# A change to a kernel

A Trainium2 kernel in raw Bass. Each change is traced through the code before it is run; then its result is given, and at the end why.

## The inputs

The reference program's inputs, by name, type and shape:

~~~text
x: float32 [2, 512, 128]
ctx_768: float32 [2, 32, 96]
L0_xattn_Wq: float32 [128, 128]
L0_xattn_bq: float32 [128]
L0_xattn_Wk: float32 [128, 96]
L0_xattn_bk: float32 [128]
L0_xattn_Wv: float32 [128, 96]
L0_xattn_bv: float32 [128]
L0_xattn_Wo: float32 [128, 128]
L0_xattn_bo: float32 [128]
L0_ffn_norm_scale: float32 [128]
L0_ffn_wg: float32 [128, 16]
L0_ffn_bg: float32 [16]
L0_ffn_w1: float32 [16, 128, 256]
L0_ffn_b1: float32 [16, 256]
L0_ffn_w2: float32 [16, 128, 128]
L0_ffn_b2: float32 [16, 128]
~~~

## The kernel

This version passes the check below.

~~~python
import concourse.bass as bass
from concourse import mybir
from contextlib import ExitStack
FP32 = mybir.dt.float32
FP32R = mybir.dt.float32r
BF16 = mybir.dt.bfloat16
U32 = mybir.dt.uint32
ALU = mybir.AluOpType
ACT = mybir.ActivationFunctionType
AX = mybir.AxisListType
B = 2
T = 4
P = 128
N = T * P
D = 128
C = 96
KV = 32
H = 16
HD = D // H
G = 4
HG = H // G
VW = HD + 1
E = 16
I = 128
K = 4
TOP = 8
SCALE = 1.0 / float(HD) ** 0.5
EPS = 1e-5
LIMIT = 7.0
ALPHA = 1.702
GELU_AT_LIMIT = LIMIT / (1.0 + 2.718281828459045 ** (-ALPHA * LIMIT))
PACK = {}
_at = 0
for _name, _n in (("wqT", D), ("woT", D), ("ident", P), ("wg", E), ("head_mask", H), ("group_mask", HG),
                  ("iota", E), ("bq", 1), ("norm_scale", 1)):
    PACK[_name] = (_at, _at + _n)
    _at += _n
PACK_COLS = _at
CTX = {"wkT": (0, D), "wvT": (D, 2 * D), "ctxT": (2 * D, 2 * D + B * KV)}
CTX_COLS = 2 * D + B * KV
W1 = 2 * I
Q = 4
QUADS = E // Q
def build(nc, x, pack, ctx, rows, b2, w1, w2, b1, out):
    gate_rows = nc.dram_tensor("gate_rows", (E, B, N), FP32).ap()
    st = ExitStack()
    with st:
        def sb(name, shape, dt=FP32):
            return st.enter_context(nc.sbuf_tensor(name, shape, dt))
        def sem(name):
            return st.enter_context(nc.semaphore(name))
        x_sb = sb("x_sb", [P, B, T, D])
        pk = sb("pk", [P, PACK_COLS])
        cx = sb("cx", [C + 1, CTX_COLS])
        row_sb = sb("row_sb", [P, D + E])
        b2_sb = sb("b2_sb", [E, D])
        w1_sb = sb("w1_sb", [D, E * W1])
        b1_sb = sb("b1_sb", [I, 2 * E])
        b1p = sb("b1p", [I, E])
        def par(name):
            return pk[:, PACK[name][0]:PACK[name][1]]
        def cpar(name):
            return cx[:, CTX[name][0]:CTX[name][1]]
        ident = par("ident")
        half = sb("half", [P, T])
        ctx4 = sb("ctx4", [C + 1, B, G, KV])
        KT = sb("KT", [D, B, KV])
        KBD = sb("KBD", [D, B, H, KV])
        VBD = sb("VBD", [P, B, G, HG, VW])
        xb = sb("xb", [P, B, T, D])
        stats = sb("stats", [P, B, T, 6])
        mv = sb("mv", [P, B, T, 2])
        ve = sb("ve", [P, B, T])
        rstd = sb("rstd", [P, B, T])
        xl = sb("xl", [P, B, T, D])
        xlT = sb("xlT", [D, B, N])
        qT = sb("qT", [D, B, N])
        mx = sb("mx", [P, B, T, H])
        sd = sb("sd", [P, B, T, H * KV])
        pr = sb("pr", [P, B, T, H * KV])
        pT = sb("pT", [P, B, T, G * P])
        rs = sb("rs", [P, B, T, H])
        on = sb("on", [P, B, T, D])
        oT = sb("oT", [D, B, N])
        x1 = sb("x1", [P, B, T, D])
        stats2 = sb("stats2", [P, B, T, 6])
        mv2 = sb("mv2", [P, B, T, 2])
        v2a = sb("v2a", [P, B, T])
        v2b = sb("v2b", [P, B, T])
        r12 = sb("r12", [P, B, T])
        r1 = sb("r1", [P, B, T])
        r1p = sb("r1p", [P, B, T])
        mr = sb("mr", [P, B, T])
        nmr = sb("nmr", [P, B, T])
        xn = sb("xn", [P, B, T, D])
        base = sb("base", [P, B, T, D])
        baseT = sb("baseT", [D, B, N])
        xh = sb("xh", [D, B, N], FP32R)
        xlo = sb("xlo", [D, B, N], FP32R)
        wgh = sb("wgh", [D, E], FP32R)
        wgl = sb("wgl", [D, E], FP32R)
        lg = sb("lg", [P, B, T, E])
        top = sb("top", [P, B, T, TOP])
        idx = sb("idx", [P, B, T, TOP], U32)
        idf = sb("idf", [P, B, T, K])
        td = sb("td", [P, B, T, K])
        te = sb("te", [P, B, T, K])
        ts = sb("ts", [P, B, T])
        tr = sb("tr", [P, B, T])
        gk = sb("gk", [P, B, T, K])
        oh = sb("oh", [P, B, T * K, E])
        og = sb("og", [P, B, T * K, E])
        gate = sb("gate", [P, B, T, E])
        gT = sb("gT", [E, B, N])
        w1h = [sb(f"w1h{s}", [D, W1], FP32R) for s in range(Q)]
        w1l = [sb(f"w1l{s}", [D, W1], FP32R) for s in range(Q)]
        w2s = [sb(f"w2s{s}", [I, D]) for s in range(Q)]
        gates_sb = [[sb(f"gates{b}{s}", [P, N]) for s in range(Q)] for b in range(B)]
        NS = 4
        ge = [sb(f"ge{s}", [I, N]) for s in range(NS)]
        bt = [sb(f"bt{s}", [I, N]) for s in range(NS)]
        pg = [sb(f"pg{s}", [I, N]) for s in range(NS)]
        sg = [sb(f"sg{s}", [I, N]) for s in range(NS)]
        o_sb = sb("o_sb", [D, B, N])
        warm = sb("warm", [P, N], BF16)
        bank = [st.enter_context(nc.psum_tensor(f"bank{i}", [P, N], FP32)) for i in range(8)]
        XT, QW = bank[0], bank[1]
        SC = bank[2:6]
        PT = bank[6:8]
        XNT = [bank[2], bank[6]]
        BST = [bank[3], bank[7]]
        LGP = [bank[4], bank[6]]
        GTP = [bank[5], bank[7]]
        ACC = bank[0:2]
        HB = bank[2:4]
        HA = bank[4:6]
        pk_in = sem("pk_in")
        x_in = [sem(f"x_in{b}") for b in range(B)]
        ctx_in = sem("ctx_in")
        rows_in = sem("rows_in")
        b1_in = sem("b1_in")
        b2_in = sem("b2_in")
        w1_in = [sem(f"w1_in{q}") for q in range(QUADS)]
        w2_in = [sem(f"w2_in{s}") for s in range(Q)]
        gates_in = [[sem(f"gates_in{b}{s}") for s in range(Q)] for b in range(B)]
        half_set = sem("half_set"); warm_set = sem("warm_set")
        ctx4_made = sem("ctx4_made"); kv_psum = sem("kv_psum"); kt_made = sem("kt_made")
        kbd_made = sem("kbd_made"); vbd_made = sem("vbd_made"); xb_made = sem("xb_made")
        stats_made = sem("stats_made"); mv_made = sem("mv_made"); ve_made = sem("ve_made")
        rstd_made = sem("rstd_made"); xl_made = sem("xl_made"); xlT_psum = sem("xlT_psum")
        xlT_made = sem("xlT_made"); q_psum = sem("q_psum"); q_made = sem("q_made")
        scores_psum = sem("scores_psum"); mx_made = sem("mx_made"); sd_made = sem("sd_made")
        pr_made = sem("pr_made"); pT_psum = sem("pT_psum"); pT_made = sem("pT_made"); pv_psum = sem("pv_psum")
        rs_made = sem("rs_made"); on_made = sem("on_made"); oT_psum = sem("oT_psum"); oT_made = sem("oT_made")
        wo_psum = sem("wo_psum"); x1_made = sem("x1_made"); stats2_made = sem("stats2_made")
        mv2_made = sem("mv2_made"); v2a_made = sem("v2a_made"); v2b_made = sem("v2b_made")
        r12_made = sem("r12_made"); r1_made = sem("r1_made"); mr_made = sem("mr_made"); nmr_made = sem("nmr_made")
        xn_made = sem("xn_made"); base_made = sem("base_made"); xnT_psum = sem("xnT_psum")
        baseT_psum = sem("baseT_psum"); baseT_made = sem("baseT_made")
        wgh_made = sem("wgh_made"); wgl_made = sem("wgl_made"); xh_made = sem("xh_made"); xlo_made = sem("xlo_made")
        lg_psum = sem("lg_psum"); lg_made = sem("lg_made"); top_made = sem("top_made"); idx_made = sem("idx_made")
        idf_made = sem("idf_made"); td_made = sem("td_made"); te_made = sem("te_made"); ts_made = sem("ts_made")
        tr_made = sem("tr_made"); gk_made = sem("gk_made"); oh_made = sem("oh_made"); og_made = sem("og_made")
        gate_made = sem("gate_made"); gT_psum = sem("gT_psum"); gT_made = sem("gT_made")
        gates_out = [sem(f"gates_out{b}") for b in range(B)]
        b1p_made = sem("b1p_made")
        first_w1h = sem("first_w1h"); first_w1l = sem("first_w1l")
        w1h_made = sem("w1h_made"); w1l_made = sem("w1l_made")
        hb_psum = sem("hb_psum"); ha_psum = sem("ha_psum")
        ge_made = sem("ge_made"); bt_made = sem("bt_made"); pg_made = sem("pg_made"); sg_made = sem("sg_made")
        down_done = sem("down_done"); o_made = sem("o_made")
        out_done = [sem(f"out_done{b}") for b in range(B)]
        def raw_w1(e):
            return w1_sb[:, bass.ds(e * W1, W1)]
        block = st.enter_context(nc.Block())
        @block.sync
        def _(sp):
            sp.dma_start(x_sb[:, 0], x[0].rearrange("(p t) c -> p t c", t=T)).then_inc(x_in[0], 16)
            sp.dma_start(x_sb[:, 1], x[1].rearrange("(p t) c -> p t c", t=T)).then_inc(x_in[1], 16)
            sp.dma_start(row_sb[:, 0:D], rows[0:D].partition_broadcast(P)).then_inc(rows_in, 16)
            sp.dma_start(row_sb[:, D:D + E], rows[D:D + E].partition_broadcast(P)).then_inc(rows_in, 16)
            for q in range(QUADS):
                sp.dma_start(w1_sb[:, q * Q * W1:(q + 1) * Q * W1],
                             w1[:, q * Q * W1:(q + 1) * Q * W1]).then_inc(w1_in[q], 16)
                if q == 0:
                    for s in range(Q):
                        sp.dma_start(w2s[s][:], w2[s]).then_inc(w2_in[s], 16)
                    sp.dma_start(b1_sb[:], b1).then_inc(b1_in, 16)
                    sp.dma_start(b2_sb[:], b2).then_inc(b2_in, 16)
            for b in range(B):
                sp.wait_ge(gT_made, b + 1)
                sp.dma_start(gate_rows[:, b], gT[:, b]).then_inc(gates_out[b], 16)
                sp.wait_ge(gates_out[b], 16)
                for s in range(Q):
                    sp.dma_start(gates_sb[b][s][:], gate_rows[s, b].partition_broadcast(P)
                                 ).then_inc(gates_in[b][s], 16)
            with sp.Fori(0, QUADS - 1) as q:
                for b in range(B):
                    for s in range(Q):
                        sp.wait_ge(pg_made, q * (B * Q) + (b * Q + s + 1))
                        sp.dma_start(gates_sb[b][s][:],
                                     gate_rows[bass.ds(q * Q + (Q + s), 1), b].partition_broadcast(P)
                                     ).then_inc(gates_in[b][s], 16)
                        if b == B - 1:
                            sp.wait_ge(down_done, q * (B * Q) + (b * Q + s + 1))
                            sp.dma_start(w2s[s][:], w2[bass.ds(q * Q + (Q + s), 1)].rearrange("a i d -> (a i) d")
                                         ).then_inc(w2_in[s], 16)
            for b in range(B):
                sp.wait_ge(o_made, b + 1)
                sp.dma_start(out[:, b], o_sb[:, b]).then_inc(out_done[b], 16)
            for b in range(B):
                sp.wait_ge(out_done[b], 16)
        @block.gpsimd
        def _(pool):
            nc.gpsimd.memset(half[:], -0.5).then_inc(half_set, 1)
            pool.wait_ge(half_set, 1)
            for b in range(B):
                pool.wait_ge(ve_made, b + 1)
                nc.gpsimd.tensor_tensor(rstd[:, b], ve[:, b], half[:], ALU.pow).then_inc(rstd_made, 1)
            pool.wait_ge(rows_in, 32)
            for b in range(B):
                pool.wait_ge(x_in[b], 16)
                nc.gpsimd.tensor_tensor(xb[:, b], x_sb[:, b],
                                        row_sb[:, 0:D].unsqueeze(1).to_broadcast([P, T, D]),
                                        ALU.add).then_inc(xb_made, 1)
            pool.wait_ge(pk_in, 16)
            nc.gpsimd.tensor_copy(wgh[:], par("wg")).then_inc(wgh_made, 1)
            pool.wait_ge(wgh_made, 1)
            nc.gpsimd.tensor_tensor(wgl[:], par("wg"), wgh[:].bitcast(FP32), ALU.subtract).then_inc(wgl_made, 1)
            pool.wait_ge(w1_in[0], 16)
            for s in range(Q):
                nc.gpsimd.tensor_copy(w1h[s][:], raw_w1(s)).then_inc(first_w1h, 1)
                pool.wait_ge(first_w1h, s + 1)
                nc.gpsimd.tensor_tensor(w1l[s][:], raw_w1(s), w1h[s][:].bitcast(FP32),
                                        ALU.subtract).then_inc(first_w1l, 1)
            pool.wait_ge(b1_in, 16)
            nc.gpsimd.tensor_scalar(b1p[:], b1_sb[:, E:2 * E], 1.0, None, ALU.add).then_inc(b1p_made, 1)
            for b in range(B):
                pool.wait_ge(v2b_made, b + 1)
                nc.gpsimd.tensor_tensor(r12[:, b], v2b[:, b], half[:], ALU.pow).then_inc(r12_made, 1)
                pool.wait_ge(v2a_made, b + 1)
                nc.gpsimd.tensor_tensor(r1[:, b], v2a[:, b], half[:], ALU.pow).then_inc(r1_made, 1)
                pool.wait_ge(r1_made, b + 1)
                nc.gpsimd.tensor_tensor(mr[:, b], mv2[:, b, :, 0], r1[:, b], ALU.mult).then_inc(mr_made, 1)
                nc.gpsimd.tensor_scalar(r1p[:, b], r1[:, b], 1.0, None, ALU.add).then_inc(nmr_made, 1)
                pool.wait_ge(mr_made, b + 1)
                nc.gpsimd.tensor_scalar(nmr[:, b], mr[:, b], -1.0, None, ALU.mult).then_inc(nmr_made, 1)
        @block.vector
        def _(dve):
            def moments(b):
                dve.wait_ge(x_in[b], 16)
                for t in range(T):
                    nc.vector.bn_stats(stats[:, b, t], x_sb[:, b, t]).then_inc(stats_made, 1)
                for t in range(T):
                    dve.wait_ge(stats_made, b * T + t + 1)
                    nc.vector.bn_aggr(mv[:, b, t], stats[:, b, t]).then_inc(mv_made, 1)
                dve.wait_ge(mv_made, T * (b + 1))
                nc.vector.tensor_scalar(ve[:, b], mv[:, b, :, 1], EPS, None, ALU.add).then_inc(ve_made, 1)
            def normalise(b):
                dve.wait_ge(rstd_made, b + 1)
                for t in range(T):
                    nc.vector.tensor_scalar(xl[:, b, t], x_sb[:, b, t], mv[:, b, t, 0:1], rstd[:, b, t:t + 1],
                                            ALU.subtract, ALU.mult).then_inc(xl_made, 1)
            def maximum(n):
                dve.wait_ge(scores_psum, n + 1)
                nc.vector.tensor_reduce(mx[:, n // T, n % T], SC[n % T][:].rearrange("p (h k) -> p h k", h=H),
                                        AX.X, ALU.max).then_inc(mx_made, 1)
            def less_maximum(n):
                dve.wait_ge(mx_made, n + 1)
                nc.vector.tensor_tensor(sd[:, n // T, n % T].rearrange("p (h k) -> p h k", h=H),
                                        SC[n % T][:].rearrange("p (h k) -> p h k", h=H),
                                        mx[:, n // T, n % T].unsqueeze(2).to_broadcast([P, H, KV]),
                                        ALU.subtract).then_inc(sd_made, 1)
            def one_over_sum(n):
                dve.wait_ge(pv_psum, n + 1)
                nc.vector.reciprocal(rs[:, n // T, n % T],
                                     PT[n % 2][:, 0:H * VW].rearrange("p (h d) -> p h d", h=H)[:, :, HD]
                                     ).then_inc(rs_made, 1)
            def divide(n):
                dve.wait_ge(rs_made, n + 1)
                nc.vector.tensor_tensor(on[:, n // T, n % T].rearrange("p (h d) -> p h d", h=H),
                                        PT[n % 2][:, 0:H * VW].rearrange("p (h d) -> p h d", h=H)[:, :, 0:HD],
                                        rs[:, n // T, n % T].unsqueeze(2).to_broadcast([P, H, HD]),
                                        ALU.mult).then_inc(on_made, 1)
            def residual(b):
                dve.wait_ge(wo_psum, b + 1)
                dve.wait_ge(xb_made, b + 1)
                nc.vector.tensor_tensor(x1[:, b], QW[:].rearrange("p (t c) -> p t c", t=T), xb[:, b],
                                        ALU.add).then_inc(x1_made, 1)
                dve.wait_ge(x1_made, b + 1)
                for t in range(T):
                    nc.vector.bn_stats(stats2[:, b, t], x1[:, b, t]).then_inc(stats2_made, 1)
                for t in range(T):
                    dve.wait_ge(stats2_made, b * T + t + 1)
                    nc.vector.bn_aggr(mv2[:, b, t], stats2[:, b, t]).then_inc(mv2_made, 1)
                dve.wait_ge(mv2_made, T * (b + 1))
                nc.vector.tensor_scalar(v2b[:, b], mv2[:, b, :, 1], 1.0 + EPS, EPS * EPS, ALU.mult,
                                        ALU.add).then_inc(v2b_made, 1)
                nc.vector.tensor_scalar(v2a[:, b], mv2[:, b, :, 1], EPS, None, ALU.add).then_inc(v2a_made, 1)
            def renormalise(b):
                dve.wait_ge(r12_made, b + 1)
                for t in range(T):
                    nc.vector.tensor_scalar(xn[:, b, t], x1[:, b, t], mv2[:, b, t, 0:1], r12[:, b, t:t + 1],
                                            ALU.subtract, ALU.mult).then_inc(xn_made, 1)
            def low_part(b):
                dve.wait_ge(xh_made, b + 1)
                nc.vector.scalar_tensor_tensor(xlo[:, b], XNT[b][:], par("norm_scale"), xh[:, b].bitcast(FP32),
                                               ALU.mult, ALU.subtract).then_inc(xlo_made, 1)
            def choose(b):
                dve.wait_ge(lg_psum, b + 1)
                nc.vector.tensor_tensor(lg[:, b], LGP[b][:, 0:T * E].rearrange("p (t e) -> p t e", t=T),
                                        row_sb[:, D:D + E].unsqueeze(1).to_broadcast([P, T, E]),
                                        ALU.add).then_inc(lg_made, 1)
                dve.wait_ge(lg_made, b + 1)
                for t in range(T):
                    nc.vector.max(top[:, b, t], lg[:, b, t]).then_inc(top_made, 1)
                dve.wait_ge(top_made, T * (b + 1))
                nc.vector.tensor_tensor(td[:, b], top[:, b, :, 0:K], top[:, b, :, 0:1].to_broadcast([P, T, K]),
                                        ALU.subtract).then_inc(td_made, 1)
                for t in range(T):
                    nc.vector.max_index(idx[:, b, t], top[:, b, t], lg[:, b, t]).then_inc(idx_made, 1)
                dve.wait_ge(idx_made, T * (b + 1))
                nc.vector.tensor_copy(idf[:, b], idx[:, b, :, 0:K]).then_inc(idf_made, 1)
                dve.wait_ge(te_made, b + 1)
                nc.vector.tensor_reduce(ts[:, b], te[:, b], AX.X, ALU.add).then_inc(ts_made, 1)
            def weigh(b):
                dve.wait_ge(idf_made, b + 1)
                nc.vector.tensor_tensor(oh[:, b], par("iota").unsqueeze(1).to_broadcast([P, T * K, E]),
                                        idf[:, b].rearrange("p t k -> p (t k)").unsqueeze(2)
                                        .to_broadcast([P, T * K, E]), ALU.is_equal).then_inc(oh_made, 1)
                dve.wait_ge(ts_made, b + 1)
                nc.vector.reciprocal(tr[:, b], ts[:, b]).then_inc(tr_made, 1)
                dve.wait_ge(tr_made, b + 1)
                nc.vector.tensor_tensor(gk[:, b], te[:, b], tr[:, b].unsqueeze(2).to_broadcast([P, T, K]),
                                        ALU.mult).then_inc(gk_made, 1)
                dve.wait_ge(gk_made, b + 1)
                dve.wait_ge(oh_made, b + 1)
                nc.vector.tensor_tensor(og[:, b], oh[:, b],
                                        gk[:, b].rearrange("p t k -> p (t k)").unsqueeze(2)
                                        .to_broadcast([P, T * K, E]), ALU.mult).then_inc(og_made, 1)
                dve.wait_ge(og_made, b + 1)
                nc.vector.tensor_reduce(gate[:, b], og[:, b].rearrange("p (t k) e -> p t e k", t=T),
                                        AX.X, ALU.add).then_inc(gate_made, 1)
            def upper(n, j, e):
                dve.wait_ge(hb_psum, n + 1)
                nc.vector.tensor_scalar(bt[j % NS][:], HB[j % 2][:], b1p[:, bass.ds(e, 1)], LIMIT + 1.0,
                                        ALU.add, ALU.min).then_inc(bt_made, 1)
            def gated(n, j, q):
                dve.wait_ge(bt_made, n + 1)
                dve.wait_ge(gates_in[j // Q][j % Q], q * 16 + 16)
                nc.vector.scalar_tensor_tensor(pg[j % NS][:], bt[j % NS][:], 1.0 - LIMIT, gates_sb[j // Q][j % Q][:],
                                               ALU.max, ALU.mult).then_inc(pg_made, 1)
            def product(n, j):
                dve.wait_ge(ge_made, n + 1)
                dve.wait_ge(pg_made, n + 1)
                nc.vector.scalar_tensor_tensor(sg[j % NS][:], ge[j % NS][:], GELU_AT_LIMIT, pg[j % NS][:],
                                               ALU.min, ALU.mult).then_inc(sg_made, 1)
            nc.vector.memset(warm[:], 0.0).then_inc(warm_set, 1)
            moments(0)
            dve.wait_ge(ctx_in, 16)
            nc.vector.tensor_copy(ctx4[:], cpar("ctxT").rearrange("c (b k) -> c b k", b=B).unsqueeze(2)
                                  .to_broadcast([C + 1, B, G, KV])).then_inc(ctx4_made, 1)
            normalise(0)
            moments(1)
            dve.wait_ge(kv_psum, 1)
            nc.vector.tensor_copy(KT[:], PT[0][:, 0:B * KV].rearrange("p (b k) -> p b k", b=B)).then_inc(kt_made, 1)
            dve.wait_ge(kt_made, 1)
            dve.wait_ge(pk_in, 16)
            for b in range(B):
                nc.vector.tensor_tensor(KBD[:, b], KT[:, b].unsqueeze(1).to_broadcast([D, H, KV]),
                                        par("head_mask").unsqueeze(2).to_broadcast([D, H, KV]),
                                        ALU.mult).then_inc(kbd_made, 1)
            normalise(1)
            dve.wait_ge(kv_psum, 2)
            for b in range(B):
                for g in range(G):
                    nc.vector.tensor_tensor(
                        VBD[:, b, g, :, 0:HD],
                        PT[1][:, b * D + g * 32:b * D + g * 32 + 32].rearrange("p (j d) -> p j d", d=HD),
                        par("group_mask").unsqueeze(2).to_broadcast([P, HG, HD]), ALU.mult).then_inc(vbd_made, 1)
                nc.vector.tensor_copy(VBD[:, b, :, :, HD], par("group_mask").unsqueeze(1)
                                      .to_broadcast([P, G, HG])).then_inc(vbd_made, 1)
            for n in range(B * T + 3):
                if n >= 3:
                    one_over_sum(n - 3)
                if n < B * T:
                    maximum(n)
                if n >= 3:
                    divide(n - 3)
                if 1 <= n <= B * T:
                    less_maximum(n - 1)
                if n == B * T:
                    residual(0)
            dve.wait_ge(rows_in, 32)
            renormalise(0)
            residual(1)
            low_part(0)
            choose(0)
            renormalise(1)
            weigh(0)
            dve.wait_ge(b1p_made, 1)
            upper(0, 0, 0)
            low_part(1)
            gated(0, 0, 0)
            upper(1, 1, 1)
            choose(1)
            product(0, 0)
            gated(1, 1, 0)
            weigh(1)
            for j in (2, 3):
                upper(j, j, j)
                product(j - 1, j - 1)
                gated(j, j, 0)
            def step(q, k):
                n, j = q * (B * Q) + (Q + k), (Q + k) % (B * Q)
                later = k // Q
                upper(n, j, q * Q + (Q * later + j % Q))
                product(n - 1, (j - 1) % (B * Q))
                gated(n, j, q + later)
            with dve.Fori(0, QUADS - 1) as q:
                for k in range(B * Q):
                    step(q, k)
                    if 1 <= k <= Q:
                        s = k - 1
                        dve.wait_ge(w1h_made, q * Q + (s + 1))
                        nc.vector.tensor_tensor(w1l[s][:], raw_w1(q * Q + (Q + s)), w1h[s][:].bitcast(FP32),
                                                ALU.subtract).then_inc(w1l_made, 1)
            for k in range(Q):
                step(QUADS - 1, k)
            product(B * E - 1, B * Q - 1)
            for b in range(B):
                dve.wait_ge(down_done, B * E - Q * (B - 1 - b))
                dve.wait_ge(baseT_made, b + 1)
                nc.vector.tensor_tensor(o_sb[:, b], ACC[b][:], baseT[:, b], ALU.add).then_inc(o_made, 1)
        @block.scalar
        def _(act):
            act.dma_start(cx[:], ctx).then_inc(ctx_in, 16)
            act.dma_start(pk[:], pack).then_inc(pk_in, 16)
            nc.scalar.preload_act_table(ACT.Exp)
            def query(b):
                act.wait_ge(xlT_psum, b + 1)
                nc.scalar.copy(xlT[:, b], XT[:]).then_inc(xlT_made, 1)
                act.wait_ge(q_psum, b + 1)
                nc.scalar.activation(qT[:, b], QW[:], ACT.Identity, bias=par("bq")).then_inc(q_made, 1)
            def exponential(n):
                act.wait_ge(sd_made, n + 1)
                nc.scalar.activation(pr[:, n // T, n % T], sd[:, n // T, n % T], ACT.Exp,
                                     scale=SCALE).then_inc(pr_made, 1)
            def out_of_psum(n):
                act.wait_ge(pT_psum, n + 1)
                nc.scalar.copy(pT[:, n // T, n % T], PT[n % 2][:]).then_inc(pT_made, 1)
            def output(b):
                act.wait_ge(oT_psum, b + 1)
                nc.scalar.copy(oT[:, b], XT[:]).then_inc(oT_made, 1)
            def bases(b):
                act.wait_ge(nmr_made, 2 * (b + 1))
                for t in range(T):
                    nc.scalar.activation(base[:, b, t], x1[:, b, t], ACT.Identity, bias=nmr[:, b, t:t + 1],
                                         scale=r1p[:, b, t:t + 1]).then_inc(base_made, 1)
            def high_part(b):
                act.wait_ge(xnT_psum, b + 1)
                nc.scalar.activation(xh[:, b], XNT[b][:], ACT.Copy, scale=par("norm_scale")).then_inc(xh_made, 1)
            def base_out(b):
                act.wait_ge(baseT_psum, b + 1)
                nc.scalar.copy(baseT[:, b], BST[b][:]).then_inc(baseT_made, 1)
            def choice(b):
                act.wait_ge(td_made, b + 1)
                nc.scalar.activation(te[:, b], td[:, b], ACT.Exp).then_inc(te_made, 1)
            def gates(b):
                act.wait_ge(gT_psum, b + 1)
                nc.scalar.copy(gT[:, b], GTP[b][0:E, :]).then_inc(gT_made, 1)
            def activate(n, j, e):
                act.wait_ge(ha_psum, n + 1)
                nc.scalar.activation(ge[j % NS][:], HA[j % 2][:], ACT.Gelu_apprx_sigmoid,
                                     bias=b1_sb[:, bass.ds(e, 1)]).then_inc(ge_made, 1)
            act.wait_ge(pk_in, 16)
            query(0)
            query(1)
            for n in range(B * T + 1):
                if n < B * T:
                    exponential(n)
                if n:
                    out_of_psum(n - 1)
                if n == B * T - 1:
                    output(0)
            output(1)
            high_part(0)
            bases(0)
            choice(0)
            base_out(0)
            high_part(1)
            gates(0)
            act.wait_ge(b1_in, 16)
            activate(0, 0, 0)
            choice(1)
            bases(1)
            base_out(1)
            gates(1)
            for j in range(1, Q):
                activate(j, j, j)
            def step(q, k):
                n, j = q * (B * Q) + (Q + k), (Q + k) % (B * Q)
                activate(n, j, q * Q + (Q * (k // Q) + j % Q))
            for q in range(1, QUADS):
                act.wait_ge(w1_in[q], 16)
            with act.Fori(0, QUADS - 1) as q:
                for k in range(B * Q):
                    step(q, k)
                    if k < Q:
                        nc.scalar.copy(w1h[k][:], raw_w1(q * Q + (Q + k))).then_inc(w1h_made, 1)
            for k in range(Q):
                step(QUADS - 1, k)
        @block.tensor
        def _(pe):
            def warm_up(count):
                for _ in range(count):
                    nc.tensor.matmul(SC[0][:], warm[:, 0:P], warm[:], start=True, stop=True)
            def project(b):
                for t in range(T):
                    pe.wait_ge(xl_made, b * T + t + 1)
                    if b and t == 0:
                        pe.wait_ge(xlT_made, b)
                    last = nc.tensor.transpose(XT[:, t * P:(t + 1) * P], xl[:, b, t], ident)
                last.then_inc(xlT_psum, 1)
            def queries(b):
                pe.wait_ge(xlT_made, b + 1)
                if b:
                    pe.wait_ge(q_made, b)
                nc.tensor.matmul(QW[:], par("wqT"), xlT[:, b], start=True, stop=True).then_inc(q_psum, 1)
            def scores(n):
                b, t = n // T, n % T
                if t == 0:
                    pe.wait_ge(q_made, b + 1)
                    pe.wait_ge(kbd_made, b + 1)
                if b:
                    pe.wait_ge(sd_made, n - T + 1)
                nc.tensor.matmul(SC[t][:], qT[:, b, t * P:(t + 1) * P], KBD[:, b].rearrange("p h k -> p (h k)"),
                                 start=True, stop=True).then_inc(scores_psum, 1)
            def transpose_probs(n):
                pe.wait_ge(pr_made, n + 1)
                if n >= 2:
                    pe.wait_ge(on_made, n - 1)
                for g in range(G):
                    last = nc.tensor.transpose(PT[n % 2][:, g * P:(g + 1) * P],
                                               pr[:, n // T, n % T, g * P:(g + 1) * P], ident)
                last.then_inc(pT_psum, 1)
            def values(n):
                pe.wait_ge(pT_made, n + 1)
                for g in range(G):
                    last = nc.tensor.matmul(PT[n % 2][:, g * HG * VW:(g + 1) * HG * VW],
                                            pT[:, n // T, n % T, g * P:(g + 1) * P],
                                            VBD[:, n // T, g].rearrange("p j d -> p (j d)"), start=True, stop=True)
                last.then_inc(pv_psum, 1)
            def transpose_output(b):
                for t in range(T):
                    pe.wait_ge(on_made, b * T + t + 1)
                    last = nc.tensor.transpose(XT[:, t * P:(t + 1) * P], on[:, b, t], ident)
                last.then_inc(oT_psum, 1)
            def combine(b):
                pe.wait_ge(oT_made, b + 1)
                if b:
                    pe.wait_ge(x1_made, b)
                for t in range(T):
                    last = nc.tensor.matmul(QW[:, t * P:(t + 1) * P], oT[:, b, t * P:(t + 1) * P], par("woT"),
                                            start=True, stop=True)
                last.then_inc(wo_psum, 1)
            def transpose_xn(b):
                for t in range(T):
                    pe.wait_ge(xn_made, b * T + t + 1)
                    last = nc.tensor.transpose(XNT[b][:, t * P:(t + 1) * P], xn[:, b, t], ident)
                last.then_inc(xnT_psum, 1)
            def transpose_base(b):
                pe.wait_ge(base_made, T * (b + 1))
                for t in range(T):
                    last = nc.tensor.transpose(BST[b][:, t * P:(t + 1) * P], base[:, b, t], ident)
                last.then_inc(baseT_psum, 1)
            def logits(b):
                pe.wait_ge(xh_made, b + 1)
                pe.wait_ge(xlo_made, b + 1)
                pe.wait_ge(wgl_made, 1)
                for t in range(T):
                    o, c = LGP[b][:, t * E:(t + 1) * E], slice(t * P, (t + 1) * P)
                    nc.tensor.matmul(o, xh[:, b, c], wgh[:], start=True, stop=False)
                    nc.tensor.matmul(o, xlo[:, b, c], wgh[:], start=False, stop=False)
                    last = nc.tensor.matmul(o, xh[:, b, c], wgl[:], start=False, stop=True)
                last.then_inc(lg_psum, 1)
            def transpose_gates(b):
                pe.wait_ge(gate_made, b + 1)
                if b:
                    pe.wait_ge(baseT_made, b + 1)
                for t in range(T):
                    last = nc.tensor.transpose(GTP[b][0:E, t * P:(t + 1) * P], gate[:, b, t], ident)
                last.then_inc(gT_psum, 1)
            def bias_term(b):
                pe.wait_ge(gT_made, b + 1)
                pe.wait_ge(b2_in, 16)
                nc.tensor.matmul(ACC[b][:], b2_sb[:], gT[:, b], start=True, stop=False, skip_group_check=True)
            def up(n, j):
                s, b = j % Q, j // Q
                for cols, dst, done, read in ((slice(I, 2 * I), HB[j % 2], hb_psum, bt_made),
                                              (slice(0, I), HA[j % 2], ha_psum, ge_made)):
                    if not isinstance(n, int) or n >= 2:
                        pe.wait_ge(read, n - 1)
                    nc.tensor.matmul(dst[:], w1h[s][:, cols], xh[:, b], start=True, stop=False)
                    nc.tensor.matmul(dst[:], w1h[s][:, cols], xlo[:, b], start=False, stop=False)
                    nc.tensor.matmul(dst[:], w1l[s][:, cols], xh[:, b], start=False, stop=True).then_inc(done, 1)
            def down(n, j, q, last=False):
                s, b = j % Q, j // Q
                pe.wait_ge(sg_made, n + 1)
                if b == 0:
                    pe.wait_ge(w2_in[s], q * 16 + 16)
                nc.tensor.matmul(ACC[b][:], w2s[s][:], sg[j % NS][:], start=False, stop=last,
                                 skip_group_check=True).then_inc(down_done, 1)
            pe.wait_ge(warm_set, 1)
            warm_up(5)
            pe.wait_ge(ctx_in, 16)
            pe.wait_ge(ctx4_made, 1)
            nc.tensor.matmul(PT[0][:, 0:B * KV], cpar("wkT"), cpar("ctxT"), start=True, stop=True).then_inc(kv_psum, 1)
            for b in range(B):
                last = nc.tensor.matmul(PT[1][:, b * D:(b + 1) * D], ctx4[:, b].rearrange("c g k -> c (g k)"),
                                        cpar("wvT"), start=True, stop=True)
            last.then_inc(kv_psum, 1)
            pe.wait_ge(pk_in, 16)
            project(0)
            queries(0)
            project(1)
            scores(0)
            scores(1)
            queries(1)
            pe.wait_ge(vbd_made, (G + 1) * B)
            for n in range(B * T + 1):
                if n < B * T:
                    transpose_probs(n)
                if n + 2 < B * T:
                    scores(n + 2)
                if n:
                    values(n - 1)
                if n == B * T - 2:
                    transpose_output(0)
                if n == B * T - 1:
                    combine(0)
            transpose_output(1)
            transpose_xn(0)
            combine(1)
            logits(0)
            transpose_base(0)
            transpose_xn(1)
            pe.wait_ge(lg_made, 1)
            pe.wait_ge(first_w1l, Q)
            pe.wait_ge(baseT_made, 1)
            transpose_gates(0)
            up(0, 0)
            logits(1)
            pe.wait_ge(x1_made, 2)
            bias_term(0)
            pe.wait_ge(gT_made, 1)
            up(1, 1)
            transpose_base(1)
            down(0, 0, 0)
            up(2, 2)
            transpose_gates(1)
            down(1, 1, 0)
            up(3, 3)
            bias_term(1)
            def step(q, k):
                n, j = q * (B * Q) + (Q + k), (Q + k) % (B * Q)
                if k >= Q:
                    pe.wait_ge(w1l_made, q * Q + (k - Q + 1))
                up(n, j)
                down(n - 2, (j - 2) % (B * Q), q + (1 if k - 2 >= Q else 0))
            with pe.Fori(0, QUADS - 1) as q:
                for k in range(B * Q):
                    step(q, k)
            for k in range(Q):
                step(QUADS - 1, k)
            for n in (B * E - 2, B * E - 1):
                down(n, n % (B * Q), QUADS - 1, last=True)
def kernel(x, ctx_768, L0_xattn_Wq, L0_xattn_bq, L0_xattn_Wk, L0_xattn_bk, L0_xattn_Wv, L0_xattn_bv,
           L0_xattn_Wo, L0_xattn_bo, L0_ffn_norm_scale, L0_ffn_wg, L0_ffn_bg, L0_ffn_w1, L0_ffn_b1,
           L0_ffn_w2, L0_ffn_b2):
    import numpy as np
    import concourse.bacc as bacc
    from concourse.bass_utils import run_bass_kernel_spmd
    a = [np.asarray(v) for v in (x, ctx_768, L0_xattn_Wq, L0_xattn_bq, L0_xattn_Wk, L0_xattn_bk, L0_xattn_Wv,
                                 L0_xattn_bv, L0_xattn_Wo, L0_xattn_bo, L0_ffn_norm_scale, L0_ffn_wg, L0_ffn_bg,
                                 L0_ffn_w1, L0_ffn_b1, L0_ffn_w2, L0_ffn_b2)]
    x, ctx, wq, bq, wk, bk, wv, bv, wo, bo, ns, wg, bg, w1, b1, w2, b2 = a
    f = np.float32
    p = np.arange(P)
    ident = np.eye(P, dtype=f)
    head_mask = (p[:, None] // HD == np.arange(H)[None]).astype(f)
    group_mask = (p[:, None] // KV == np.arange(HG)[None]).astype(f)
    iota = np.broadcast_to(np.arange(E, dtype=f), (P, E))
    pack = np.concatenate([wq.T, wo.T, ident, wg, head_mask, group_mask, iota, bq[:, None], ns[:, None]], axis=1)
    ctx_pack = np.concatenate([
        np.concatenate([wk.T, bk[None]], axis=0),
        np.concatenate([wv.T, bv[None]], axis=0),
        np.concatenate([ctx.reshape(B * KV, C).T, np.ones((1, B * KV), f)], axis=0)], axis=1)
    w1s = w1.reshape(E, D, I, 2).transpose(1, 0, 3, 2).reshape(D, E * W1)
    b1s = b1.reshape(E, I, 2).transpose(1, 2, 0).reshape(I, 2 * E)
    rows = np.concatenate([bo, bg])
    arrays = {"x": x, "pack": pack, "ctx": ctx_pack, "rows": rows, "b2": b2, "w1": w1s, "w2": w2,
              "b1": b1s}
    arrays = {k: np.ascontiguousarray(v) for k, v in arrays.items()}
    nc = bacc.Bacc("TRN2", target_bir_lowering=False, num_devices=1)
    args = [nc.dram_tensor(f"in_{k}", v.shape, mybir.dt.from_np(v.dtype), kind="ExternalInput").ap()
            for k, v in arrays.items()]
    out = nc.dram_tensor("out", (D, B, N), FP32, kind="ExternalOutput").ap()
    build(nc, *args, out)
    r = run_bass_kernel_spmd(nc, [{f"in_{k}": v for k, v in arrays.items()}], core_ids=[0])
    got = r.results[0]["out"]
    return np.ascontiguousarray(got.reshape(D, B, T, P).transpose(1, 3, 2, 0).reshape(B, N, D))
~~~

## The check

Each version is built for the chip and then run in the instruction-level simulator with its race detector on. The run must end, and the outputs must be finite and agree with the reference within bounds. A version can fail by a data race, a semaphore race, a deadlock, NaN or inf, wrong values, a read of memory that it has not written, or a refusal by the build. The simulator fills memory that was never written with NaN and refuses most reads of bytes that still belong to an earlier tile.

## Change 1, to the kernel above

~~~diff
--- before.py
+++ after.py
@@ -23,6 +23,7 @@
 E = 16
 I = 128
 K = 4
+LAG = 4
 TOP = 8
 SCALE = 1.0 / float(HD) ** 0.5
 EPS = 1e-5
@@ -127,10 +128,10 @@
         XT, QW = bank[0], bank[1]
         SC = bank[2:6]
         PT = bank[6:8]
-        XNT = [bank[2], bank[6]]
-        BST = [bank[3], bank[7]]
-        LGP = [bank[4], bank[6]]
-        GTP = [bank[5], bank[7]]
+        XNT = [bank[2], bank[7]]
+        LGP = [bank[3], bank[6]]
+        GTP = [bank[6], bank[6]]
+        BST = [bank[6], bank[7]]
         ACC = bank[0:2]
         HB = bank[2:4]
         HA = bank[4:6]
@@ -321,9 +322,9 @@
                     nc.vector.max_index(idx[:, b, t], top[:, b, t], lg[:, b, t]).then_inc(idx_made, 1)
                 dve.wait_ge(idx_made, T * (b + 1))
                 nc.vector.tensor_copy(idf[:, b], idx[:, b, :, 0:K]).then_inc(idf_made, 1)
+            def weigh(b):
                 dve.wait_ge(te_made, b + 1)
                 nc.vector.tensor_reduce(ts[:, b], te[:, b], AX.X, ALU.add).then_inc(ts_made, 1)
-            def weigh(b):
                 dve.wait_ge(idf_made, b + 1)
                 nc.vector.tensor_tensor(oh[:, b], par("iota").unsqueeze(1).to_broadcast([P, T * K, E]),
                                         idf[:, b].rearrange("p t k -> p (t k)").unsqueeze(2)
@@ -380,16 +381,16 @@
                         par("group_mask").unsqueeze(2).to_broadcast([P, HG, HD]), ALU.mult).then_inc(vbd_made, 1)
                 nc.vector.tensor_copy(VBD[:, b, :, :, HD], par("group_mask").unsqueeze(1)
                                       .to_broadcast([P, G, HG])).then_inc(vbd_made, 1)
-            for n in range(B * T + 3):
-                if n >= 3:
-                    one_over_sum(n - 3)
+            for n in range(B * T + LAG):
+                if n >= LAG:
+                    one_over_sum(n - LAG)
+                if 1 <= n <= B * T:
+                    less_maximum(n - 1)
+                if n >= LAG:
+                    divide(n - LAG)
                 if n < B * T:
                     maximum(n)
-                if n >= 3:
-                    divide(n - 3)
-                if 1 <= n <= B * T:
-                    less_maximum(n - 1)
-                if n == B * T:
+                if n == T + LAG + 1:
                     residual(0)
             dve.wait_ge(rows_in, 32)
             renormalise(0)
@@ -399,13 +400,13 @@
             renormalise(1)
             weigh(0)
             dve.wait_ge(b1p_made, 1)
+            low_part(1)
             upper(0, 0, 0)
-            low_part(1)
-            gated(0, 0, 0)
             upper(1, 1, 1)
             choose(1)
+            gated(0, 0, 0)
+            gated(1, 1, 0)
             product(0, 0)
-            gated(1, 1, 0)
             weigh(1)
             for j in (2, 3):
                 upper(j, j, j)
@@ -430,7 +431,7 @@
             product(B * E - 1, B * Q - 1)
             for b in range(B):
                 dve.wait_ge(down_done, B * E - Q * (B - 1 - b))
-                dve.wait_ge(baseT_made, b + 1)
+                dve.wait_ge(baseT_made, B)
                 nc.vector.tensor_tensor(o_sb[:, b], ACC[b][:], baseT[:, b], ALU.add).then_inc(o_made, 1)
         @block.scalar
         def _(act):
@@ -461,7 +462,7 @@
                 act.wait_ge(xnT_psum, b + 1)
                 nc.scalar.activation(xh[:, b], XNT[b][:], ACT.Copy, scale=par("norm_scale")).then_inc(xh_made, 1)
             def base_out(b):
-                act.wait_ge(baseT_psum, b + 1)
+                act.wait_ge(baseT_psum, B - b)
                 nc.scalar.copy(baseT[:, b], BST[b][:]).then_inc(baseT_made, 1)
             def choice(b):
                 act.wait_ge(td_made, b + 1)
@@ -485,19 +486,20 @@
                     output(0)
             output(1)
             high_part(0)
+            choice(0)
             bases(0)
-            choice(0)
-            base_out(0)
             high_part(1)
             gates(0)
             act.wait_ge(b1_in, 16)
             activate(0, 0, 0)
+            activate(1, 1, 1)
             choice(1)
             bases(1)
+            activate(2, 2, 2)
+            gates(1)
+            activate(3, 3, 3)
             base_out(1)
-            gates(1)
-            for j in range(1, Q):
-                activate(j, j, j)
+            base_out(0)
             def step(q, k):
                 n, j = q * (B * Q) + (Q + k), (Q + k) % (B * Q)
                 activate(n, j, q * Q + (Q * (k // Q) + j % Q))
@@ -571,6 +573,8 @@
                 last.then_inc(xnT_psum, 1)
             def transpose_base(b):
                 pe.wait_ge(base_made, T * (b + 1))
+                if b == 0:
+                    pe.wait_ge(gT_made, 2)
                 for t in range(T):
                     last = nc.tensor.transpose(BST[b][:, t * P:(t + 1) * P], base[:, b, t], ident)
                 last.then_inc(baseT_psum, 1)
@@ -578,6 +582,8 @@
                 pe.wait_ge(xh_made, b + 1)
                 pe.wait_ge(xlo_made, b + 1)
                 pe.wait_ge(wgl_made, 1)
+                if b:
+                    pe.wait_ge(gT_made, 1)
                 for t in range(T):
                     o, c = LGP[b][:, t * E:(t + 1) * E], slice(t * P, (t + 1) * P)
                     nc.tensor.matmul(o, xh[:, b, c], wgh[:], start=True, stop=False)
@@ -587,16 +593,20 @@
             def transpose_gates(b):
                 pe.wait_ge(gate_made, b + 1)
                 if b:
-                    pe.wait_ge(baseT_made, b + 1)
+                    pe.wait_ge(lg_made, 2)
                 for t in range(T):
                     last = nc.tensor.transpose(GTP[b][0:E, t * P:(t + 1) * P], gate[:, b, t], ident)
                 last.then_inc(gT_psum, 1)
             def bias_term(b):
                 pe.wait_ge(gT_made, b + 1)
                 pe.wait_ge(b2_in, 16)
+                pe.wait_ge(x1_made, 2)
                 nc.tensor.matmul(ACC[b][:], b2_sb[:], gT[:, b], start=True, stop=False, skip_group_check=True)
             def up(n, j):
                 s, b = j % Q, j // Q
+                if isinstance(n, int) and n < Q:
+                    pe.wait_ge(first_w1l, n + 1)
+                    pe.wait_ge(lg_made, 1)
                 for cols, dst, done, read in ((slice(I, 2 * I), HB[j % 2], hb_psum, bt_made),
                                               (slice(0, I), HA[j % 2], ha_psum, ge_made)):
                     if not isinstance(n, int) or n >= 2:
@@ -624,44 +634,38 @@
             project(0)
             queries(0)
             project(1)
-            scores(0)
-            scores(1)
-            queries(1)
             pe.wait_ge(vbd_made, (G + 1) * B)
-            for n in range(B * T + 1):
+            for n in range(B * T + 3):
+                if n == 2:
+                    queries(1)
                 if n < B * T:
-                    transpose_probs(n)
-                if n + 2 < B * T:
-                    scores(n + 2)
-                if n:
-                    values(n - 1)
-                if n == B * T - 2:
+                    scores(n)
+                if n >= 3:
+                    values(n - 3)
+                if 2 <= n < B * T + 2:
+                    transpose_probs(n - 2)
+                if n == T + LAG:
                     transpose_output(0)
-                if n == B * T - 1:
+                if n == T + LAG + 1:
                     combine(0)
             transpose_output(1)
             transpose_xn(0)
             combine(1)
             logits(0)
-            transpose_base(0)
+            up(0, 0)
             transpose_xn(1)
-            pe.wait_ge(lg_made, 1)
-            pe.wait_ge(first_w1l, Q)
-            pe.wait_ge(baseT_made, 1)
             transpose_gates(0)
-            up(0, 0)
+            up(1, 1)
             logits(1)
-            pe.wait_ge(x1_made, 2)
             bias_term(0)
-            pe.wait_ge(gT_made, 1)
-            up(1, 1)
-            transpose_base(1)
             down(0, 0, 0)
             up(2, 2)
             transpose_gates(1)
             down(1, 1, 0)
             up(3, 3)
+            transpose_base(1)
             bias_term(1)
+            transpose_base(0)
             def step(q, k):
                 n, j = q * (B * Q) + (Q + k), (Q + k) % (B * Q)
                 if k >= Q:
~~~

### Trace

1. Diff in order.
 - `LAG = 4` is new.
 - Banks: XNT becomes 2,7; LGP 3,6; GTP 6,6; BST 6,7.
 - The `te_made` wait and the `ts` reduce move from `choose` to the head of `weigh`.
 - DVE attention loop: 12 trips with divide lag 4, `less_maximum(n-1)` before `maximum(n)`, `residual(0)` at n=9.
 - DVE tail: `low_part(1)`, `upper(0)`, `upper(1)`, `choose(1)`, `gated(0)`, `gated(1)`, `product(0)`, `weigh(1)`. The final add waits `baseT_made` 2.
 - ACT: `base_out(b)` waits `baseT_psum` at `B - b`; `choice(0)` precedes `bases(0)`; activates 1 to 3 are spread out; `base_out(1)` precedes `base_out(0)`.
 - PE: new waits in `transpose_base(0)`, `logits(1)`, `transpose_gates(1)`, `bias_term` and `up`; a new attention loop of 11 trips; a new tail order.

2. PE attention, first trips. Does `queries(1)` at n=2 block ACT? ACT `query(1)` needs `q_psum` 2 before `exponential(0)`. PE trips 0 and 1 issue only scores(0) and scores(1), needing `q_made` 1 and `kbd_made` 1. At n=2 PE issues `queries(1)` (`xlT_made` 2, `q_made` 1), scores(2), then `transpose_probs(0)`, which needs `pr_made` 1. No wait points backwards.

3. The vbd wait. The count is (4+1)*2=10, and DVE makes five increments per b. That DVE code needs `kv_psum` 2 and `rstd_made` 2, both produced without the scores. PT[0]'s reader for KT finished before `kbd_made` 1, and PT[1]'s readers finished by `vbd_made` 10, so later transposes into PT are ordered.

4. Middle trip, PE n=5. scores(5) waits `sd_made` 2. values(2) waits `pT_made` 3; ACT's `out_of_psum(2)` follows `exponential(3)`, which needs `sd_made` 4, from DVE n=4. That trip first does `one_over_sum(0)`, `pv_psum` 1, from PE n=3. `transpose_probs(3)` waits `on_made` 2: DVE n=5 does `one_over_sum(1)` (`pv_psum` 2, PE n=4), `less_maximum(4)` (scores(4), PE n=4), then `divide(1)`. All these lie earlier on PE.

5. Bank safety in that loop. PT[n%2] is rewritten by `transpose_probs(n)` only after `on_made` n-1, meaning `divide(n-2)` is complete, and that divide waited `rs_made`. `values(n)` waits for ACT's read through `pT_made`. SC[t] is rewritten after `sd_made` n-3, and that subtraction itself waited for the maximum. Different engines never share a bank unordered here.

6. Last trips. PE n=8: values(5), transpose_probs(6), `transpose_output(0)` with `on_made` 4. ACT at n=7 runs `exponential(7)`, `out_of_psum(6)`, then `output(0)`; the probabilities it copies were transposed before `transpose_output(0)`. `exponential(7)` needs `sd_made` 8 from DVE n=8, behind `one_over_sum(4)`, `pv_psum` 5, PE n=7. PE n=9: values(6), transpose_probs(7) with `on_made` 6, `combine(0)` with `oT_made` 1. DVE n=9 performs `divide(5)` before `residual(0)`, which waits `wo_psum` 1. So `on_made` 6 is available before DVE stops there. PE n=10 gives values(7); DVE n=11 consumes it. The ranges match.

7. XT and QW. `transpose_output(0)` overwrites XT after `xlT_made` 2 (waited in `queries(1)`); `transpose_output(1)` follows `combine(0)`'s `oT_made` 1. `combine(0)` overwrites QW after scores(4) waited `q_made` 2. `combine(1)` waits `x1_made` 1.

8. PE tail to `up(0,0)`. Bank 2 holds XNT[0]; its readers are closed by `xh_made` 1 and `xlo_made` 1 in `logits(0)`. Bank 3 (LGP[0]) had SC[1], whose last subtraction preceded `pr_made` 6. `up(0,0)` writes banks 2 and 4 after `first_w1l` 1 and `lg_made` 1. Can `lg_made` stall? `choose(0)` needs only `lg_psum` 1, already issued. `up(1,1)` writes bank 3 after `lg_made` 1 and bank 5.

9. Bank 7: `transpose_xn(1)` overwrites PT[1] after `transpose_output(1)` waited `on_made` 8. DVE `renormalise(1)` follows `choose(0)`, which no longer waits for ACT. Then `low_part(1)` needs `xh_made` 2, from ACT after `choice(0)`, `bases(0)`; neither needs PE work that is later.

10. Bank 6 has four users. gates(0) transposes go in after `gate_made` 1, behind `on_made` 8. `logits(1)` follows `gT_made` 1, so ACT has read them. `transpose_gates(1)` waits `lg_made` 2, so DVE has read the logits. `transpose_base(0)` waits `gT_made` 2, so ACT `gates(1)` has read. Each hand-over has a completion wait. `logits(1)` starts every 16-column group with `start=True` and closes it before the next, so the bank-wide clearing of written bits that the Trainium skill's PSUM page describes harms no open sum.

11. The moved reduce. `weigh(0)` waits `te_made` 1; ACT `choice(0)` needs `td_made` 1 from `choose(0)`. For b=1, ACT `choice(1)` follows `activate(1)`, needing `ha_psum` 2, and PE issues `up(1,1)` before `logits(1)`. `ts_made` is still waited before the reciprocal.

12. Could the middle of the tail be circular? `upper(1)` needs `hb_psum` 2 (before `logits(1)`). `choose(1)` needs `lg_psum` 2, whose `xlo_made` 2 came earlier on DVE and `gT_made` 1 from ACT before `activate(0)`. `bias_term(0)` waits `x1_made` 2, so bank 1 is read. `down(0)` needs `sg_made` 1, reached after `gated(0)`, `gated(1)` with gates DMAs triggered by `gT_made` 1. `up(2)` needs `bt_made` 1, `ge_made` 1. `transpose_gates(1)` needs `weigh(1)`, which precedes `upper(2)`. `down(1)` needs product(1), after `upper(2)` with `hb_psum` 3: already issued. `up(3)` needs counts 2 and 2.

13. Reversed bases. PE's first is `transpose_base(1)`: `base_made` 8, bank 7, readers closed in `logits(1)`; it makes `baseT_psum` 1. ACT `base_out(1)` waits 2-1=1. `transpose_base(0)` makes 2; `base_out(0)` waits 2. ACT reaches `gates(1)` before either, after `activate(2)` with `ha_psum` 3. `activate(3)` needs `up(3)`, also before the bases. `baseT_made` no longer names b by count, but DVE waits for 2, covering both.

14. Entry to the dynamic loop. `up(4)` waits `bt_made` 3 and `ge_made` 3; weights 0 to 3 were each waited by `first_w1l` n+1 in the four static calls. The `isinstance(n, int)` test skips register expressions. `activate(4)` reuses ge[0]: `ha_psum` 5 follows PE's `down(1)`, so product(0) had finished. product(4) reuses sg[0] after `upper(5)` saw `hb_psum` 6, behind `down(0)`. ACT's first `w1h[0]` overwrite follows `activate(4)`, and DVE's `w1l[0]` write follows `w1h_made` 1. The reuse holds.

15. Bank 1 for `bias_term(1)`: `x1_made` 2 and `gT_made` 2. Bank 0: `oT_made` 2 in `combine(1)`. All operand shapes and engines are unchanged, with no new memory.

16. No fault emerged. The riskiest access is bank 6 passing from gates to logits to gates to bases; the lines closing it are `pe.wait_ge(gT_made, 1)`, `pe.wait_ge(lg_made, 2)` and `pe.wait_ge(gT_made, 2)`. The reversed `baseT_psum` count comes next and agrees with PE's order. The forecast is a pass.

Verdict before the run: it passes the check (chance of passing: 92 in 100).

### Result

The version passed the check.

## Why change 1 passed

A near version deadlocked:

~~~text
DeadlockException: Deadlock detected!
simulate(): machine quiescent with 47 timeline(s) still parked — deadlock:
  core 0 I-226: parked on SemWait { wait: SyncWait { sync_type: semaphore, id: 156, ant_name: Some("v2b_made"), wait_mode: sem_ge_imm, wait_value: Some(1), wait_reg: None }, receive_overhead_ns: 35 }
  core 0 I-318: parked on SemWait { wait: SyncWait { sync_type: semaphore, id: 140, ant_name: Some("scores_psum"), wait_mode: sem_ge_imm, wait_value: Some(4), wait_reg: None }, receive_overhead_ns: 7 }
[cut]
~~~

From that version to this one:

~~~diff
--- before.py
+++ after.py
@@ -637,5 +637,5 @@
             pe.wait_ge(vbd_made, (G + 1) * B)
             for n in range(B * T + 3):
-                if n == T - 1:
+                if n == 2:
                     queries(1)
                 if n < B * T:
~~~

The riskiest place is the rewritten attention loop on the tensor queue. ACT runs `query(0)` and `query(1)` before `exponential(0)`, and `query(1)` waits for `q_psum` 2, which only `queries(1)` raises. PE's first wait on ACT's probabilities is `pe.wait_ge(pr_made, n + 1)` in `transpose_probs(0)`, reached at n=2. The line `if n == 2:` puts `queries(1)` at the head of that same trip, so ACT is released first.

The near version has `if n == T - 1:`, which is n=3. PE issues scores(0), scores(1) and scores(2), then stops in `transpose_probs(0)` for `pr_made` 1. ACT is held in `query(1)` and never reaches `exponential(0)`. `scores_psum` stays at 3. DVE does `less_maximum(2)` and stops in `maximum(3)`, exactly the printed wait for `scores_psum` 4. The wait for `v2b_made` 1 is Pool, downstream of `residual(0)`. The PE and ACT waits fall in the cut part of the message and follow from the code.

The deciding rule is from the code: each engine's block runs its waits in program order, so the increment must precede, on its own queue, any wait that depends on it. The simulator pass alone proves nothing about the chip.

The trace in hindsight. The forecast was right. Step 2 decided it: it asked whether `queries(1)` at n=2 holds ACT, and placed it ahead of `transpose_probs(0)`, the very order the near version breaks. Recounted: `sd_made` 2 and `on_made` 2 at PE n=5; `on_made` 6 at n=9, supplied by `divide(5)` before `residual(0)`; 11 PE trips and 12 DVE trips; `baseT_psum` 1 for b=1 and 2 for b=0. The result settles the doubts on the lag of 4 and the reversed bases as far as the simulator checks them; bank 6's three hand-overs between its four tail users are closed by their waits in the code. No step rested on left-out lines.

To carry over. When a matmul is moved into a later trip of a software-pipelined loop, find the first wait on that queue whose producer, on another engine, must first consume the moved matmul's result. The matmul must be issued before that wait.
